# A change to a kernel

A Trainium2 kernel in raw Bass. Each change is traced through the code before it is run; then its result is given, and at the end why.

## The inputs

From the reference program:

~~~python
kernel_name = 'mk_macaron_d1_jaxref_r8_f2df39'
~~~

The reference program's inputs, by name, type and shape:

~~~text
L0_attn_x: float32 [16, 256, 128]
L0_attn_Wp: float32 [128, 32]
L0_attn_bp: float32 [32]
L0_attn_Wo: float32 [32, 128]
L0_attn_bo: float32 [128]
L0_attn_log_neg_lambdas: float32 [2, 16]
L0_attn_B_param: float32 [2, 16]
L0_attn_C_param: float32 [2, 16, 16]
L0_attn_ln_gamma: float32 [128]
L0_attn_ln_beta: float32 [128]
L0_ffn_w1_w: float32 [512, 128]
L0_ffn_w1_s: float32 [512]
L0_ffn_w2_w: float32 [512, 128]
L0_ffn_w2_s: float32 [512]
L0_ffn_h1_w: float32 [512, 512]
L0_ffn_h1_s: float32 [512]
L0_ffn_h2_w: float32 [512, 512]
L0_ffn_h2_s: float32 [512]
L0_ffn_w3_w: float32 [128, 512]
L0_ffn_w3_s: float32 [128]
~~~

## The kernel

This version passes the check below.

~~~python
import concourse.bass as bass
from concourse import mybir
from contextlib import ExitStack
f32 = mybir.dt.float32
f32r = mybir.dt.float32r
u16 = mybir.dt.uint16
i32 = mybir.dt.int32
ALU = mybir.AluOpType
ACT = mybir.ActivationFunctionType
AX = mybir.AxisListType
P = 128
BATCH, SEQ = 16, 256
TOK = 512
NT = BATCH * SEQ // TOK
SUB = TOK // P
SB = TOK // SEQ
HID = 512
KB = HID // P
CH = 32
HEADS, DH = 2, 16
EPS = 1e-5
UNITS = 2 * NT
W1, W2 = 0, HID
H1, H2 = 2 * HID, 2 * HID + KB * HID
W3 = 2 * HID + 2 * KB * HID
WCOLS = W3 + KB * P
SECTIONS = [(W1, W2), (W2, H1), (H1, H2), (H2, W3), (W3, WCOLS)]
FIRST_CHECKS = 2
CHECKS = FIRST_CHECKS + 2 + KB + 1
def b_unit(t):
    if isinstance(t, int) and t >= NT - 2:
        return UNITS - NT + t
    return t * 2 + 3
IDLE = 6
POOL_STEPS, DVE_STEPS = 14, 40
class Steps:
    def __init__(self, eng, sem):
        self.eng, self.sem, self.base, self.n = eng, sem, 0, 0
    def add(self, ins):
        self.n += 1
        ins.then_inc(self.sem, 1)
        return self.base + self.n
    def wait(self, value):
        self.eng.wait_ge(self.sem, value)
    def enter(self, i, first, per_turn):
        self.start, self.first, self.per_turn = self.base + self.n, first, per_turn
        self.base, self.n = (i - first) * per_turn + self.start, 0
    def leave(self, turns):
        assert self.n == self.per_turn, (self.n, self.per_turn)
        self.base, self.n = self.start + turns * self.per_turn, 0
class Phase:
    def __init__(self, n, start=True, finish=None, mix=None, prepare=None, norm=None, late=False, after=None,
                 stats=None):
        self.n, self.start, self.finish, self.mix, self.prepare = n, start, finish, mix, prepare
        self.norm, self.late = norm, late
        self.stats = stats
        self.after = after
HEAD_LATE = Phase(2, finish=("A", 1), mix=0, prepare=("B", 0), norm=0, late=True)
HEAD = [
    Phase(0, prepare=("A", 1), stats=2),
    Phase(1, finish=("A", 0), prepare=("A", 2)),
    HEAD_LATE,
    Phase(3, finish=("A", 2), mix=1, prepare=("A", 3), norm=1, after=HEAD_LATE, stats=3),
]
LOOP_FIRST, LOOP_END = 2, NT - 2
def loop_phases(i):
    return [
        Phase(i * 2, finish=("B", i - 2), mix=i, prepare=("B", i - 1), stats=i + 2),
        Phase(i * 2 + 1, finish=("A", i + 1), prepare=("A", i + 2), norm=i),
    ]
TAIL_LATE = Phase(2 * NT - 2, finish=("B", NT - 3), mix=NT - 1, prepare=("B", NT - 1), norm=NT - 1, late=True)
TAIL = [
    Phase(2 * NT - 4, finish=("B", NT - 4), mix=NT - 2, prepare=("B", NT - 3)),
    Phase(2 * NT - 3, finish=("A", NT - 1), prepare=("B", NT - 2), norm=NT - 2),
    TAIL_LATE,
    Phase(2 * NT - 1, finish=("B", NT - 2), after=TAIL_LATE),
    Phase(2 * NT, start=False, finish=("B", NT - 1)),
]
def tile_of(a, t):
    return a[:, t] if isinstance(t, int) else a[:, bass.ds(t, 1)].rearrange("p o s f -> p (o s) f")
def above(value, least):
    return not isinstance(value, int) or value >= least
def macaron_kernel(nc, x, weights, scales, rows, wp, cmat, wo, chan, out):
    ctx = ExitStack()
    with ctx:
        def sb(name, shape, dt=f32):
            return ctx.enter_context(nc.sbuf_tensor(name, shape, dt))
        def pb(name):
            return ctx.enter_context(nc.psum_tensor(name, [P, TOK], f32))
        def sem(name):
            return ctx.enter_context(nc.semaphore(name))
        w_raw = sb("w_raw", [P, WCOLS])
        w_hi = sb("w_hi", [P, WCOLS], f32r)
        w_lo = sb("w_lo", [P, WCOLS], f32r)
        low_half = sb("low_half", [P, 2 * HID], mybir.dt.bfloat16)
        odd_cols = sb("odd_cols", [P, CHECKS])
        odd_flag = sb("odd_flag", [1, 2], i32)
        ones_col = sb("ones_col", [P, 1])
        scale_in = sb("scale_in", [P, 5, KB])
        half_s1 = sb("half_s1", [P, KB])
        gate_s = sb("gate_s", [P, KB])
        half_s3 = sb("half_s3", [P, 1])
        row_in = sb("row_in", [P, 3, P])
        bo_bc, gamma_bc, beta_bc = (row_in[:, r, :] for r in range(3))
        bo4 = sb("bo4", [P, SUB, P])
        beta4 = sb("beta4", [P, SUB, P])
        ident = sb("ident", [P, P])
        wp_pad = sb("wp_pad", [P, SB, P])
        c_diag = sb("c_diag", [CH, SB, CH])
        wo_in = sb("wo_in", [CH, P])
        cwo = sb("cwo", [P, SB, P])
        chan_in = sb("chan_in", [SB * CH, 3])
        lam_t = sb("lam_t", [SB * CH, 1])
        lam = sb("lam", [SB * CH, SEQ])
        act_idle = sb("act_idle", [P, 1])
        pool_idle, dve_idle = sb("pool_idle", [P, IDLE]), sb("dve_idle", [P, IDLE])
        minus_half = sb("minus_half", [P, SUB])
        x_all = sb("x_all", [P, NT, SUB, P])
        x2_all = sb("x2_all", [P, NT, SUB, P])
        x1 = sb("x1", [P, SUB, P])
        x2 = sb("x2", [P, SUB, P])
        xn_a = sb("xn_a", [P, SUB, P])
        xn_b = sb("xn_b", [P, SUB, P])
        z = sb("z", [P, SUB, P])
        z_bo = sb("z_bo", [P, SUB, P])
        x1_beta = sb("x1_beta", [P, SUB, P])
        mixed = sb("mixed", [P, SUB, P])
        centred = sb("centred", [P, SUB, P])
        out_sb = sb("out_sb", [P, SUB, P])
        ln = {k: dict(stats=sb(f"stats_{k}", [P, SUB, 6]), mv=sb(f"mv_{k}", [P, SUB, 2]),
                      var=sb(f"var_{k}", [P, SUB]), neg=sb(f"neg_{k}", [P, SUB]), rstd=sb(f"rstd_{k}", [P, SUB])) for k in ("a", "z", "mix", "b")}
        xt_hi = sb("xt_hi", [P, TOK], f32r)
        xt_lo = sb("xt_lo", [P, TOK], f32r)
        z_t = sb("z_t", [P, TOK])
        tanh_g = sb("tanh_g", [P, 2, TOK])
        gate = sb("gate", [P, 2, TOK])
        h1f = sb("h1f", [P, 2, TOK])
        h1_hi = sb("h1_hi", [P, KB, TOK], f32r)
        h1_lo = sb("h1_lo", [P, KB, TOK], f32r)
        hf = sb("hf", [P, 2, TOK])
        h2_hi = sb("h2_hi", [P, KB, TOK], f32r)
        h2_lo = sb("h2_lo", [P, KB, TOK], f32r)
        h3_hi = sb("h3_hi", [P, KB, TOK], f32r)
        h3_lo = sb("h3_lo", [P, KB, TOK], f32r)
        y_t = sb("y_t", [P, TOK])
        u_in = sb("u_in", [SB * CH, SEQ])
        state = sb("state", [P, SEQ])
        ps_g = [pb(f"ps_g{j}") for j in range(2)]
        ps_u = [pb(f"ps_u{j}") for j in range(2)]
        ps_h = [pb(f"ps_h{j}") for j in range(2)]
        ps_y = pb("ps_y")
        ps_m = pb("ps_m")
        s_x = [sem(f"x_loaded{t}") for t in range(2)]
        s_xrest = sem("x_rest_loaded")
        s_w = [sem(f"weights_loaded{j}") for j in range(len(SECTIONS))]
        s_scale = sem("scales_loaded")
        s_chan = sem("channels_loaded")
        s_par = sem("params_loaded")
        s_zero = sem("zeros_written")
        s_pad = sem("padded_loaded")
        s_ident = sem("ident_ready")
        s_const = sem("dve_consts_ready")
        s_whi = sem("w_hi_ready")
        s_check = sem("weights_checked")
        s_ones = sem("ones_ready")
        s_wlo = sem("w_lo_ready")
        s_wlo_first = sem("w_lo_of_layer1_ready")
        s_oddsum = sem("odd_sum_ready")
        s_flag = sem("flag_ready")
        s_half = sem("half_scales_ready")
        s_cwo_sb = sem("cwo_ready")
        s_cwo = sem("cwo_product_ready")
        s_lam = sem("lam_tanh_ready")
        s_xn_a = sem("xn_a_ready")
        s_xn_b = sem("xn_b_ready")
        s_xt = sem("xt_transposed")
        s_xt_hi = sem("xt_hi_ready")
        s_xt_lo = sem("xt_lo_ready")
        s_l1 = sem("l1_done")
        s_tanh = sem("tanh_ready")
        s_gate = sem("gate_ready")
        s_h1f = sem("h1f_ready")
        s_h1_hi = sem("h1_hi_ready")
        s_h1_lo = sem("h1_lo_ready")
        s_hid = sem("hidden_done")
        s_hid_hi = sem("hidden_hi_ready")
        s_hid_f = sem("hidden_full_ready")
        s_hid_lo = sem("hidden_lo_ready")
        s_y = sem("y_done")
        s_y_t = sem("y_scaled")
        s_yb = sem("y_transposed")
        s_fin = sem("y_added")
        s_z_st = sem("z_stats_ready")
        s_z = sem("z_ready")
        s_zbo = sem("z_bo_ready")
        s_x1b = sem("x1_beta_ready")
        s_zt = sem("z_transposed")
        s_zt_sb = sem("z_t_ready")
        s_xp = sem("xp_done")
        s_state = sem("state_ready")
        s_mix = sem("mix_product_done")
        s_mixed = sem("mixed_ready")
        s_mix_st = sem("mix_stats_ready")
        s_mix_r = sem("mix_rstd_ready")
        s_x2 = sem("x2_ready")
        s_b_st = sem("b_stats_ready")
        s_a_st = sem("a_stats_ready")
        s_a_r = sem("a_rstd_ready")
        s_stored = sem("out_stored")
        s_dve = sem("dve_steps")
        s_pool = sem("pool_steps")
        block = ctx.enter_context(nc.Block())
        @block.sync
        def _(sp):
            sp.dma_start(x_all[:, 0], x[:, 0]).then_inc(s_x[0], 16)
            for j, (a, b) in enumerate(SECTIONS):
                sp.dma_start(w_raw[:, a:b], weights[:, a:b]).then_inc(s_w[j], 16)
            sp.dma_start(x_all[:, 1], x[:, 1]).then_inc(s_x[1], 16)
            for r in range(3):
                sp.dma_start(row_in[:, r, :], rows[r:r + 1, :].to_broadcast([P, P])).then_inc(s_par, 16)
            sp.dma_start(wo_in[:], wo).then_inc(s_par, 16)
            sp.wait_ge(s_zero, 3)
            for b in range(SB):
                sp.dma_start(wp_pad[:, b, CH * b:CH * b + CH], wp).then_inc(s_pad, 16)
                for h in range(HEADS):
                    sp.dma_start(c_diag[DH * h:DH * h + DH, b, DH * h:DH * h + DH], cmat[h]).then_inc(s_pad, 16)
            sp.dma_start(x_all[:, 2:NT], x[:, 2:NT]).then_inc(s_xrest, 16)
            def store(t):
                sp.wait_ge(s_fin, b_unit(t) + 1)
                sp.dma_start(tile_of(out, t), out_sb[:]).then_inc(s_stored, 16)
            with sp.Fori(0, NT - 2) as t:
                store(t)
            store(NT - 2)
            store(NT - 1)
            sp.wait_ge(s_stored, 16 * NT)
        N_PAR = 16 * (3 + 1)
        N_PAD = 16 * SB * (1 + HEADS)
        @block.gpsimd
        def _(pool):
            st = Steps(pool, s_pool)
            nc.gpsimd.memset(minus_half[:], -0.5).then_inc(s_zero, 1)
            v = st.add(nc.gpsimd.memset(ident[:], 0.0))
            nc.gpsimd.memset(wp_pad[:], 0.0).then_inc(s_zero, 1)
            nc.gpsimd.memset(c_diag[:], 0.0).then_inc(s_zero, 1)
            st.wait(v)
            nc.gpsimd.affine_select(out=ident[:], in_=ident[:], compare_op=ALU.not_equal, fill=1.0, base=0,
                                    pattern=[[-1, P]], channel_multiplier=1).then_inc(s_ident, 1)
            idle = [0]
            def wait_alone(semaphore, value):
                pool.wait_ge(semaphore, value)
                if not isinstance(value, int):
                    idle[0] = (idle[0] + 1) % IDLE
                    nc.gpsimd.tensor_tensor(pool_idle[:, idle[0]:idle[0] + 1], minus_half[:, 0:1],
                                            minus_half[:, 1:2], ALU.add)
            def rstd(kind):
                c = ln[kind]
                v = st.add(nc.gpsimd.tensor_scalar(c["var"][:], c["mv"][:, :, 1], EPS, None, ALU.add))
                st.wait(v)
                return nc.gpsimd.tensor_tensor(c["rstd"][:], c["var"][:], minus_half[:], ALU.pow)
            def negate_mean(kind):
                c = ln[kind]
                return nc.gpsimd.tensor_scalar(c["neg"][:], c["mv"][:, :, 0], -1.0, None, ALU.mult)
            def normalise(kind, dst, src):
                c = ln[kind]
                for s in range(SUB):
                    last = nc.gpsimd.tensor_scalar(dst[:, s, :], src[:, s, :], c["neg"][:, s:s + 1],
                                                   c["rstd"][:, s:s + 1], ALU.add, ALU.mult)
                    if s < SUB - 1:
                        st.add(last)
                return last
            def rstd_a(count):
                wait_alone(s_a_st, count)
                rstd("a").then_inc(s_a_r, 1)
            def w_to_lo(sections, signal):
                for j in sections:
                    pool.wait_ge(s_whi, j + 1)
                    for c in range(*SECTIONS[j], HID):
                        nc.gpsimd.tensor_tensor(w_lo[:, c:c + HID], w_raw[:, c:c + HID],
                                                w_hi[:, c:c + HID].bitcast(f32), ALU.subtract).then_inc(signal, 1)
            def phase(ph):
                n = ph.n
                if ph.prepare and ph.prepare[0] == "A" and above(n, 1):
                    rstd_a(ph.prepare[1] + 1)
                if ph.mix is not None and ph.after:
                    add_bo(ph.mix)
                for k in range(KB):
                    if ph.start:
                        pool.wait_ge(s_h1_hi, n * KB + k + 1)
                        if k == 0 and above(n, 1):
                            pool.wait_ge(s_hid, n * 8 - 4)
                        nc.gpsimd.tensor_tensor(h1_lo[:, k, :], h1f[:, k % 2, :], h1_hi[:, k, :].bitcast(f32),
                                                ALU.subtract).then_inc(s_h1_lo, 1)
                    if k == 1 and ph.mix is not None and not ph.after:
                        add_bo(ph.mix)
                if ph.mix is not None:
                    add_beta(ph.mix)
                if isinstance(n, int) and n == 0:
                    rstd_a(ph.prepare[1] + 1)
                if ph.norm is not None and ph.mix is None:
                    normalise_b(ph.norm)
                if isinstance(n, int) and n == 0:
                    pool.wait_ge(s_flag, 2)
                    odd = pool.value_load(odd_flag[0:1, 1:2])
                    with pool.If(odd != 0):
                        w_to_lo(range(len(SECTIONS)), s_wlo)
                if ph.mix is not None:
                    wait_alone(s_mix_st, ph.mix + 1)
                    rstd("mix").then_inc(s_mix_r, 1)
                    if ph.late:
                        normalise_b(ph.norm)
                if ph.finish and ph.finish[0] == "A":
                    t = ph.finish[1]
                    if above(t, 1):
                        pool.wait_ge(s_zt, t)
                    wait_alone(s_z_st, t + 1)
                    st.add(negate_mean("z"))
                    v = st.add(rstd("z"))
                    wait_alone(st.sem, v)
                    normalise("z", z, x1[:]).then_inc(s_z, 1)
                if ph.mix is not None and ph.norm is not None and not ph.late:
                    normalise_b(ph.norm)
            def normalise_b(t):
                if above(t, 1):
                    pool.wait_ge(s_xt, b_unit(t - 1) + 1)
                wait_alone(s_b_st, t + 1)
                st.add(negate_mean("b"))
                v = st.add(rstd("b"))
                wait_alone(st.sem, v)
                normalise("b", xn_b, x2).then_inc(s_xn_b, 1)
            def add_bo(t):
                pool.wait_ge(s_z, t + 1)
                if isinstance(t, int) and t == 0:
                    pool.wait_ge(s_const, 1)
                if above(t, 1):
                    pool.wait_ge(s_mixed, t)
                nc.gpsimd.tensor_tensor(z_bo[:], z[:], bo4[:], ALU.add).then_inc(s_zbo, 1)
            def add_beta(t):
                if above(t, 1):
                    pool.wait_ge(s_x2, t)
                nc.gpsimd.tensor_tensor(x1_beta[:], x1[:], beta4[:], ALU.add).then_inc(s_x1b, 1)
            rstd_a(1)
            pool.wait_ge(s_flag, 1)
            odd_first = pool.value_load(odd_flag[0:1, 0:1])
            with pool.If(odd_first != 0):
                w_to_lo(range(0, 2), s_wlo_first)
            for ph in HEAD:
                phase(ph)
            with pool.Fori(LOOP_FIRST, LOOP_END) as i:
                st.enter(i, LOOP_FIRST, POOL_STEPS)
                for ph in loop_phases(i):
                    phase(ph)
                st.leave(LOOP_END - LOOP_FIRST)
            for ph in TAIL:
                phase(ph)
        @block.scalar
        def _(act):
            act.dma_start(scale_in[:], scales).then_inc(s_scale, 16)
            for b in range(SB):
                act.dma_start(chan_in[CH * b:CH * b + CH, :], chan).then_inc(s_chan, 16)
            act.wait_ge(s_zero, 1)
            nc.scalar.activation(act_idle[:], minus_half[:, 0:1], ACT.Gelu).then_inc(s_lam, 1)
            def xt_to_hi(n):
                act.wait_ge(s_xt, n + 1)
                nc.scalar.activation(xt_hi[:], ps_m[:], ACT.Copy).then_inc(s_xt_hi, 1)
            def gelu_hi(q, k, scale, dst_hi):
                act.wait_ge(s_hid, q + 1)
                nc.scalar.activation(dst_hi, ps_h[k % 2][:], ACT.Gelu, scale=scale).then_inc(s_hid_hi, 1)
            def gelu_full(q, k, scale):
                if above(q, 2):
                    act.wait_ge(s_hid_lo, q - 1)
                nc.scalar.activation(hf[:, k % 2, :], ps_h[k % 2][:], ACT.Gelu, scale=scale).then_inc(s_hid_f, 1)
            def tanh(n, k):
                q = n * KB + k
                act.wait_ge(s_l1, q + 1)
                if above(q, 2):
                    act.wait_ge(s_gate, q - 1)
                nc.scalar.activation(tanh_g[:, k % 2, :], ps_g[k % 2][:], ACT.Tanh,
                                     scale=half_s1[:, k:k + 1]).then_inc(s_tanh, 1)
            def round_h1(n, k):
                act.wait_ge(s_h1f, n * KB + k + 1)
                nc.scalar.activation(h1_hi[:, k, :], h1f[:, k % 2, :], ACT.Copy).then_inc(s_h1_hi, 1)
            def gelu3_hi(n, k):
                gelu_hi(n * 8 - 4 + k, k, scale_in[:, 3, k:k + 1], h3_hi[:, k, :])
            def gelu3_full(n, k):
                gelu_full(n * 8 - 4 + k, k, scale_in[:, 3, k:k + 1])
            def gelu3(n, k):
                gelu3_hi(n, k)
                gelu3_full(n, k)
            def z_to_sbuf(t):
                act.wait_ge(s_zt, t + 1)
                nc.scalar.activation(z_t[:], ps_m[:], ACT.Copy).then_inc(s_zt_sb, 1)
            def phase(ph):
                n = ph.n
                if ph.after:
                    xt_to_hi(n)
                    gelu3(n, 0)
                    gelu3_hi(n, 1)
                    tanh(n, 0)
                    gelu3_full(n, 1)
                    tanh(n, 1)
                    round_h1(n, 0)
                    tanh(n, 2)
                    if ph.mix is not None:
                        z_to_sbuf(ph.mix)
                    round_h1(n, 1)
                    tanh(n, 3)
                    round_h1(n, 2)
                    gelu3(n, 2)
                    round_h1(n, 3)
                    gelu3(n, 3)
                elif ph.start and ph.finish:
                    tanh(n, 0)
                    tanh(n, 1)
                    round_h1(n, 0)
                    gelu3(n, 0)
                    round_h1(n, 1)
                    tanh(n, 2)
                    if ph.mix is not None:
                        z_to_sbuf(ph.mix)
                    gelu3(n, 1)
                    tanh(n, 3)
                    round_h1(n, 2)
                    gelu3(n, 2)
                    round_h1(n, 3)
                    gelu3(n, 3)
                elif ph.start:
                    tanh(n, 0)
                    check_weights(H2, H2 + HID, 3)
                    tanh(n, 1)
                    round_h1(n, 0)
                    tanh(n, 2)
                    check_weights(H2 + HID, H2 + 2 * HID, 3)
                    round_h1(n, 1)
                    tanh(n, 3)
                    check_weights(H2 + 2 * HID, H2 + 3 * HID, 3)
                    round_h1(n, 2)
                    check_weights(H2 + 3 * HID, W3, 3)
                    check_weights(W3, WCOLS, 4)
                    round_h1(n, 3)
                else:
                    for k in range(KB):
                        gelu3(n, k)
                if ph.start:
                    for k in range(KB):
                        gelu_hi(n * 8 + k, k, scale_in[:, 2, k:k + 1], h2_hi[:, k, :])
                        gelu_full(n * 8 + k, k, scale_in[:, 2, k:k + 1])
                        if k == 1 and ph.finish:
                            scale_y(n)
                        if k == 1 and ph.prepare and not ph.late:
                            xt_to_hi(n + 1)
                else:
                    scale_y(n)
            def scale_y(n):
                act.wait_ge(s_y, n)
                nc.scalar.activation(y_t[:], ps_y[:], ACT.Copy, scale=half_s3[:]).then_inc(s_y_t, 1)
            def check_weights(a, b, section):
                act.wait_ge(s_w[section], 16)
                low = w_raw[:, a:b].bitcast(u16).rearrange("p (n two) -> p n two", two=2)[:, :, 0]
                at = checks[0]
                checks[0] += 1
                nc.scalar.activation(low_half[:, 0:b - a], low, ACT.Copy,
                                     accum_out=odd_cols[:, at:at + 1]).then_inc(s_check, 1)
                act.wait_ge(s_check, at + 1)
            checks = [0]
            check_weights(W1, W2, 0)
            check_weights(W2, H1, 1)
            act.wait_ge(s_chan, 16 * SB)
            nc.scalar.activation(lam_t[:], chan_in[:, 0:1], ACT.Tanh, scale=0.5).then_inc(s_lam, 1)
            xt_to_hi(0)
            for c in range(H1, H2, 2 * HID):
                check_weights(c, c + 2 * HID, 2)
            act.wait_ge(s_half, 1)
            for ph in HEAD:
                phase(ph)
            with act.Fori(LOOP_FIRST, LOOP_END) as i:
                for ph in loop_phases(i):
                    phase(ph)
            for ph in TAIL:
                phase(ph)
        @block.vector
        def _(dve):
            st = Steps(dve, s_dve)
            idle = [0]
            def wait_alone(semaphore, value):
                dve.wait_ge(semaphore, value)
                if not isinstance(value, int):
                    idle[0] = (idle[0] + 1) % IDLE
                    nc.vector.memset(dve_idle[:, idle[0]:idle[0] + 1], 0.0)
            def layer_stats(kind, src, first_wait=None):
                for s in range(SUB):
                    v = st.add(nc.vector.bn_stats(ln[kind]["stats"][:, s, :], src(s)))
                wait_alone(st.sem, v)
                for s in range(SUB):
                    last = nc.vector.bn_aggr(ln[kind]["mv"][:, s, :], ln[kind]["stats"][:, s, :])
                    if s < SUB - 1:
                        st.add(last)
                return last
            def stats_a(t):
                src = tile_of(x_all, t)
                layer_stats("a", lambda s: src[:, s, :]).then_inc(s_a_st, 1)
            def next_stats_a(t):
                dve.wait_ge(s_xrest, 16)
                stats_a(t)
            def normalise_a(t):
                dve.wait_ge(s_a_r, t + 1)
                dve.wait_ge(s_a_st, t + 1)
                src = tile_of(x_all, t)
                for s in range(SUB):
                    last = nc.vector.tensor_scalar(xn_a[:, s, :], src[:, s, :], ln["a"]["mv"][:, s, 0:1],
                                                   ln["a"]["rstd"][:, s:s + 1], ALU.subtract, ALU.mult)
                    if s < SUB - 1:
                        st.add(last)
                last.then_inc(s_xn_a, 1)
            def xt_to_lo(n):
                dve.wait_ge(s_xt_hi, n + 1)
                nc.vector.tensor_tensor(xt_lo[:], ps_m[:], xt_hi[:].bitcast(f32), ALU.subtract).then_inc(s_xt_lo, 1)
            def hidden_lo(q, k, hi, lo):
                dve.wait_ge(s_hid_f, q + 1)
                nc.vector.tensor_tensor(lo, hf[:, k % 2, :], hi.bitcast(f32), ALU.subtract).then_inc(s_hid_lo, 1)
            def recur(t):
                dve.wait_ge(s_xp, t + 1)
                v = st.add(nc.vector.tensor_scalar(u_in[:], ps_m[0:SB * CH, 0:SEQ], chan_in[:, 2:3], chan_in[:, 1:2],
                                                   ALU.add, ALU.mult))
                st.wait(v)
                nc.vector.tensor_tensor_scan(state[0:SB * CH, :], lam[:], u_in[:], 0.0, ALU.mult,
                                             ALU.add).then_inc(s_state, 1)
            def mixer_sum(t):
                dve.wait_ge(s_mix, t + 1)
                dve.wait_ge(s_zbo, t + 1)
                nc.vector.tensor_tensor(mixed[:], ps_m[:].rearrange("p (s f) -> p s f", s=SUB), z_bo[:],
                                        ALU.add).then_inc(s_mixed, 1)
                dve.wait_ge(s_mixed, t + 1)
                layer_stats("mix", lambda s: mixed[:, s, :]).then_inc(s_mix_st, 1)
            def mixer_norm(t):
                dve.wait_ge(s_mix_r, t + 1)
                dve.wait_ge(s_mix_st, t + 1)
                for s in range(SUB):
                    v = st.add(nc.vector.scalar_tensor_tensor(
                        out=centred[:, s, :], in0=mixed[:, s, :], scalar=ln["mix"]["mv"][:, s, 0:1], in1=gamma_bc,
                        op0=ALU.subtract, op1=ALU.mult))
                dve.wait_ge(s_x1b, t + 1)
                st.wait(v)
                if above(t, 1):
                    dve.wait_ge(s_xn_b, t)
                for s in range(SUB):
                    last = nc.vector.scalar_tensor_tensor(
                        out=x2[:, s, :], in0=centred[:, s, :], scalar=ln["mix"]["rstd"][:, s:s + 1],
                        in1=x1_beta[:, s, :], op0=ALU.mult, op1=ALU.add)
                    if s < SUB - 1:
                        st.add(last)
                last.then_inc(s_x2, 1)
            def b_stats(t):
                dve.wait_ge(s_x2, t + 1)
                layer_stats("b", lambda s: x2[:, s, :]).then_inc(s_b_st, 1)
                st.add(nc.vector.tensor_copy(tile_of(x2_all, t), x2[:]))
            def finish(kind, t, n):
                dve.wait_ge(s_yb, n)
                y = ps_y[:].rearrange("p (s f) -> p s f", s=SUB)
                if kind == "A":
                    if above(t, 1):
                        dve.wait_ge(s_x1b, t)
                    nc.vector.tensor_tensor(x1[:], y, tile_of(x_all, t), ALU.add).then_inc(s_fin, 1)
                else:
                    if above(t, 1):
                        dve.wait_ge(s_stored, t * 16)
                    nc.vector.tensor_tensor(out_sb[:], y, tile_of(x2_all, t), ALU.add).then_inc(s_fin, 1)
            def finish_stats(n):
                dve.wait_ge(s_fin, n)
                layer_stats("z", lambda s: x1[:, s, :]).then_inc(s_z_st, 1)
            def gated(n, k):
                q = n * KB + k
                dve.wait_ge(s_tanh, q + 1)
                nc.vector.scalar_tensor_tensor(
                    out=gate[:, k % 2, :], in0=tanh_g[:, k % 2, :], scalar=1.0, in1=ps_g[k % 2][:],
                    op0=ALU.add, op1=ALU.mult).then_inc(s_gate, 1)
                dve.wait_ge(s_gate, q + 1)
                if above(q, 2):
                    dve.wait_ge(s_h1_hi, q - 1)
                    dve.wait_ge(s_h1_lo, q - 1)
                nc.vector.scalar_tensor_tensor(
                    out=h1f[:, k % 2, :], in0=ps_u[k % 2][:], scalar=gate_s[:, k:k + 1], in1=gate[:, k % 2, :],
                    op0=ALU.mult, op1=ALU.mult).then_inc(s_h1f, 1)
            def lo3(n, k):
                hidden_lo(n * 8 - 4 + k, k, h3_hi[:, k, :], h3_lo[:, k, :])
            def lo2(n, k):
                hidden_lo(n * 8 + k, k, h2_hi[:, k, :], h2_lo[:, k, :])
            def round_weights(a, b, section):
                dve.wait_ge(s_w[section], 16)
                return nc.vector.tensor_copy(w_hi[:, a:b], w_raw[:, a:b])
            def make_flag(f, checks):
                dve.wait_ge(s_oddsum, f + 1)
                nc.vector.tensor_reduce(odd_flag[:, f:f + 1], ps_y[0:1, 0:checks], AX.X,
                                        ALU.max).then_inc(s_flag, 1)
            def phase(ph):
                n = ph.n
                prepare_a = ph.prepare[1] if ph.prepare and ph.prepare[0] == "A" else None
                if ph.start and ph.finish:
                    if ph.after:
                        if ph.stats is not None:
                            next_stats_a(ph.stats)
                        xt_to_lo(n)
                        lo3(n, 0)
                    gated(n, 0)
                    gated(n, 1)
                    if ph.after:
                        lo3(n, 1)
                    else:
                        lo3(n, 0)
                    gated(n, 2)
                    gated(n, 3)
                    if ph.mix is not None:
                        recur(ph.mix)
                    if not ph.after:
                        lo3(n, 1)
                    if ph.mix is None and ph.norm is not None:
                        b_stats(ph.norm)
                    lo3(n, 2)
                    if ph.mix is not None:
                        mixer_sum(ph.mix)
                    lo3(n, 3)
                elif ph.start:
                    st.add(round_weights(H2, H2 + 2 * HID, 3))
                    gated(n, 0)
                    gated(n, 1)
                    st.add(round_weights(H2 + 2 * HID, H2 + 3 * HID, 3))
                    gated(n, 2)
                    dve.wait_ge(s_cwo, 1)
                    for b in range(SB):
                        rows_b = slice(CH * b, CH * b + CH)
                        last = nc.vector.tensor_copy(cwo[rows_b, b, :], ps_y[rows_b, 0:P])
                        if b < SB - 1:
                            st.add(last)
                    last.then_inc(s_cwo_sb, 1)
                    gated(n, 3)
                    round_weights(H2 + 3 * HID, W3, 3).then_inc(s_whi, 1)
                    round_weights(W3, WCOLS, 4).then_inc(s_whi, 1)
                    make_flag(1, CHECKS)
                    dve.wait_ge(s_x[1], 16)
                    stats_a(1)
                    normalise_a(prepare_a)
                    dve.wait_ge(s_par, N_PAR)
                    st.add(nc.vector.tensor_copy(bo4[:], bo_bc.unsqueeze(1).broadcast_to([P, SUB, P])))
                    nc.vector.tensor_copy(beta4[:], beta_bc.unsqueeze(1).broadcast_to([P, SUB, P])).then_inc(s_const, 1)
                else:
                    for k in range(KB):
                        lo3(n, k)
                if ph.start:
                    lo2(n, 0)
                    if prepare_a is not None and ph.finish:
                        normalise_a(prepare_a)
                    if ph.mix is not None:
                        mixer_norm(ph.mix)
                        if ph.late:
                            b_stats(ph.norm)
                    lo2(n, 1)
                    if ph.prepare and not ph.late:
                        xt_to_lo(n + 1)
                    if ph.stats is not None and not ph.after:
                        next_stats_a(ph.stats)
                    if ph.finish and ph.finish[0] == "A" and not ph.late:
                        finish(*ph.finish, n)
                        finish_stats(n)
                        lo2(n, 2)
                    else:
                        lo2(n, 2)
                        if ph.finish:
                            finish(*ph.finish, n)
                    if ph.mix is not None and ph.norm is not None and not ph.late:
                        b_stats(ph.norm)
                    lo2(n, 3)
                    if ph.finish and ph.finish[0] == "A" and ph.late:
                        finish_stats(n)
                else:
                    finish(*ph.finish, n)
            st.add(nc.vector.memset(ones_col[:], 1.0))
            st.add(nc.vector.memset(state[:], 0.0))
            st.add(nc.vector.memset(cwo[:], 0.0))
            nc.vector.memset(lam[:], 1.0).then_inc(s_ones, 1)
            dve.wait_ge(s_scale, 16)
            v = st.add(nc.vector.tensor_scalar(half_s1[:], scale_in[:, 0, :], 0.5, None, ALU.mult))
            nc.vector.tensor_scalar(half_s3[:], scale_in[:, 4, 0:1], 0.5, None, ALU.mult).then_inc(s_half, 1)
            st.wait(v)
            st.add(nc.vector.tensor_tensor(gate_s[:], half_s1[:], scale_in[:, 1, :], ALU.mult))
            dve.wait_ge(s_x[0], 16)
            stats_a(0)
            round_weights(W1, W2, 0).then_inc(s_whi, 1)
            round_weights(W2, H1, 1).then_inc(s_whi, 1)
            make_flag(0, FIRST_CHECKS)
            normalise_a(0)
            xt_to_lo(0)
            round_weights(H1, H2, 2).then_inc(s_whi, 1)
            dve.wait_ge(s_lam, 2)
            v = st.add(nc.vector.tensor_scalar(lam_t[:], lam_t[:], 0.5, 0.5, ALU.mult, ALU.add))
            st.wait(v)
            st.add(nc.vector.tensor_scalar(lam[:], lam[:], lam_t[:], None, ALU.mult))
            for ph in HEAD:
                phase(ph)
            with dve.Fori(LOOP_FIRST, LOOP_END) as i:
                st.enter(i, LOOP_FIRST, DVE_STEPS)
                for ph in loop_phases(i):
                    phase(ph)
                st.leave(LOOP_END - LOOP_FIRST)
            for ph in TAIL:
                phase(ph)
        @block.tensor
        def _(pe):
            def transpose4(dst, src):
                for s in range(SUB):
                    last = nc.tensor.transpose(dst[:, s * P:(s + 1) * P], src(s), ident[:])
                return last
            def product(dst, wcol, hi, lo, first, final, exact, lo_wait=None):
                w = w_hi[:, wcol:wcol + P]
                nc.tensor.matmul(dst, w, hi, start=first, stop=False)
                if not exact:
                    nc.tensor.matmul(dst, w_lo[:, wcol:wcol + P], hi, start=False, stop=False)
                if lo_wait:
                    pe.wait_ge(*lo_wait)
                last = nc.tensor.matmul(dst, w, lo, start=False, stop=final and exact)
                if not exact:
                    last = nc.tensor.matmul(dst, w_lo[:, wcol:wcol + P], lo, start=False, stop=final)
                return last
            def transpose_input(n, src, ready, count):
                pe.wait_ge(ready, count)
                transpose4(ps_m, lambda s: src[:, s, :]).then_inc(s_xt, 1)
            def layer1(n, k, exact):
                q = n * KB + k
                if k == 0:
                    pe.wait_ge(s_xt_hi, n + 1)
                if above(q, 2):
                    pe.wait_ge(s_gate, q - 1)
                product(ps_g[k % 2][:], W1 + k * P, xt_hi[:], xt_lo[:], True, True, exact,
                        (s_xt_lo, n + 1) if k == 0 else None)
                if above(q, 2):
                    pe.wait_ge(s_h1f, q - 1)
                product(ps_u[k % 2][:], W2 + k * P, xt_hi[:], xt_lo[:], True, True, exact).then_inc(s_l1, 1)
            def hidden(q, k, w0, hi, lo, hi_at, lo_at, exact):
                if above(q, 2):
                    pe.wait_ge(s_hid_f, q - 1)
                for j in range(KB):
                    if k == 0:
                        pe.wait_ge(hi_at[0], hi_at[1] + j + 1)
                    last = product(ps_h[k % 2][:], w0 + j * HID + k * P, hi[:, j, :], lo[:, j, :],
                                   j == 0, j == KB - 1, exact,
                                   (lo_at[0], lo_at[1] + j + 1) if k == 0 else None)
                last.then_inc(s_hid, 1)
            def last_layer(n, exact):
                if above(n, 2):
                    pe.wait_ge(s_fin, n - 1)
                for j in range(KB):
                    pe.wait_ge(s_hid_hi, n * 8 - 3 + j)
                    last = product(ps_y[:], W3 + j * P, h3_hi[:, j, :], h3_lo[:, j, :], j == 0, j == KB - 1, exact,
                                   (s_hid_lo, n * 8 - 3 + j))
                last.then_inc(s_y, 1)
            def transpose_y(n):
                pe.wait_ge(s_y_t, n)
                transpose4(ps_y, lambda s: y_t[:, s * P:(s + 1) * P]).then_inc(s_yb, 1)
            def z_transpose(t):
                pe.wait_ge(s_z, t + 1)
                transpose4(ps_m, lambda s: z[:, s, :]).then_inc(s_zt, 1)
            def project(t):
                pe.wait_ge(s_zt_sb, t + 1)
                for b in range(SB):
                    last = nc.tensor.matmul(ps_m[:, 0:SEQ], wp_pad[:, b, :], z_t[:, b * SEQ:(b + 1) * SEQ],
                                            start=b == 0, stop=b == SB - 1)
                last.then_inc(s_xp, 1)
            def mix_out(t):
                pe.wait_ge(s_state, t + 1)
                dst = ps_m[:].rearrange("p (b h f) -> p b h f", b=SB, h=SUB // SB)
                for h in range(SUB // SB):
                    last = nc.tensor.matmul(dst[:, :, h, :], state[:, h * P:(h + 1) * P], cwo[:],
                                            start=h == 0, stop=h == SUB // SB - 1, skip_group_check=True)
                last.then_inc(s_mix, 1)
            def prepare(ph):
                kind, t = ph.prepare
                if ph.mix is not None:
                    pe.wait_ge(s_mixed, ph.mix + 1)
                if kind == "A":
                    transpose_input(ph.n + 1, xn_a, s_xn_a, t + 1)
                else:
                    transpose_input(ph.n + 1, xn_b, s_xn_b, t + 1)
            def layer3(n, k, exact):
                hidden(n * 8 - 4 + k, k, H2, h2_hi, h2_lo, (s_hid_hi, n * 8 - 8), (s_hid_lo, n * 8 - 8), exact)
            def first_half(ph, exact):
                n = ph.n
                if ph.after:
                    layer3(n, 0, exact)
                    prepare(ph.after)
                    layer3(n, 1, exact)
                    layer1(n, 0, exact)
                    layer1(n, 1, exact)
                    if ph.mix is not None:
                        z_transpose(ph.mix)
                    layer1(n, 2, exact)
                    layer1(n, 3, exact)
                    layer3(n, 2, exact)
                    if ph.mix is not None:
                        project(ph.mix)
                    layer3(n, 3, exact)
                    if ph.mix is not None:
                        mix_out(ph.mix)
                elif ph.start and ph.finish:
                    layer1(n, 0, exact)
                    layer1(n, 1, exact)
                    layer3(n, 0, exact)
                    layer1(n, 2, exact)
                    if ph.mix is not None:
                        z_transpose(ph.mix)
                    layer3(n, 1, exact)
                    layer1(n, 3, exact)
                    layer3(n, 2, exact)
                    if ph.mix is not None:
                        project(ph.mix)
                    layer3(n, 3, exact)
                    if ph.mix is not None:
                        mix_out(ph.mix)
                else:
                    for k in range(KB):
                        if ph.start:
                            layer1(n, k, exact)
                        else:
                            layer3(n, k, exact)
            def second_half(ph, exact):
                n = ph.n
                if not ph.start:
                    last_layer(n, exact)
                    transpose_y(n)
                    return
                for k in range(KB):
                    hidden(n * 8 + k, k, H1, h1_hi, h1_lo, (s_h1_hi, n * KB), (s_h1_lo, n * KB), exact)
                    if k == 1 and ph.finish:
                        last_layer(n, exact)
                    if ph.prepare and k == 1 and not ph.late:
                        prepare(ph)
                    if k == 2 and ph.finish:
                        transpose_y(n)
            def phase(ph, exact):
                first_half(ph, exact)
                second_half(ph, exact)
            def all_phases(exact):
                second_half(HEAD[0], exact)
                for ph in HEAD[1:]:
                    phase(ph, exact)
                with pe.Fori(LOOP_FIRST, LOOP_END) as i:
                    for ph in loop_phases(i):
                        phase(ph, exact)
                for ph in TAIL:
                    phase(ph, exact)
            def sum_checks(checks):
                pe.wait_ge(s_check, checks)
                nc.tensor.matmul(ps_y[0:1, 0:checks], ones_col[:], odd_cols[:, 0:checks], start=True,
                                 stop=True).then_inc(s_oddsum, 1)
            pe.wait_ge(s_ones, 1)
            sum_checks(FIRST_CHECKS)
            pe.wait_ge(s_ident, 1)
            transpose_input(0, xn_a, s_xn_a, 1)
            pe.wait_ge(s_whi, 2)
            pe.wait_ge(s_flag, 1)
            odd_first = pe.value_load(odd_flag[0:1, 0:1])
            with pe.If(odd_first == 0):
                first_half(HEAD[0], exact=True)
            with pe.Else():
                pe.wait_ge(s_wlo_first, 2)
                first_half(HEAD[0], exact=False)
            pe.wait_ge(s_pad, N_PAD)
            pe.wait_ge(s_par, N_PAR)
            nc.tensor.matmul(ps_y[0:SB * CH, 0:P], c_diag[:].rearrange("k b d -> k (b d)"), wo_in[:], start=True,
                             stop=True).then_inc(s_cwo, 1)
            pe.wait_ge(s_cwo_sb, 1)
            sum_checks(CHECKS)
            pe.wait_ge(s_flag, 2)
            pe.wait_ge(s_whi, len(SECTIONS))
            odd = pe.value_load(odd_flag[0:1, 1:2])
            with pe.If(odd == 0):
                all_phases(exact=True)
            with pe.Else():
                pe.wait_ge(s_wlo, WCOLS // HID)
                all_phases(exact=False)
_OUT = ((P, NT, SUB, P), "float32")
def kernel(L0_attn_x, L0_attn_Wp, L0_attn_bp, L0_attn_Wo, L0_attn_bo, L0_attn_log_neg_lambdas, L0_attn_B_param,
           L0_attn_C_param, L0_attn_ln_gamma, L0_attn_ln_beta, L0_ffn_w1_w, L0_ffn_w1_s, L0_ffn_w2_w, L0_ffn_w2_s,
           L0_ffn_h1_w, L0_ffn_h1_s, L0_ffn_h2_w, L0_ffn_h2_s, L0_ffn_w3_w, L0_ffn_w3_s):
    import numpy as np
    import concourse.bacc as bacc
    from concourse.bass_utils import run_bass_kernel_spmd
    def blocks(w):
        w = np.asarray(w)
        o, i = w.shape
        return w.T.reshape(i // P, P, o).transpose(1, 0, 2).reshape(P, -1)
    def column(s):
        s = np.asarray(s).reshape(-1, P).T
        return np.concatenate([s, np.zeros((P, KB - s.shape[1]), s.dtype)], 1)
    arrays = {
        "x": np.asarray(L0_attn_x).reshape(NT, SUB, P, P).transpose(2, 0, 1, 3),
        "weights": np.concatenate([blocks(w) for w in (L0_ffn_w1_w, L0_ffn_w2_w, L0_ffn_h1_w, L0_ffn_h2_w,
                                                       L0_ffn_w3_w)], 1),
        "scales": np.stack([column(s) for s in (L0_ffn_w1_s, L0_ffn_w2_s, L0_ffn_h1_s, L0_ffn_h2_s,
                                                L0_ffn_w3_s)], 1),
        "rows": np.stack([np.asarray(v) for v in (L0_attn_bo, L0_attn_ln_gamma, L0_attn_ln_beta)]),
        "wp": np.asarray(L0_attn_Wp),
        "cmat": np.asarray(L0_attn_C_param),
        "wo": np.asarray(L0_attn_Wo),
        "chan": np.stack([np.asarray(v).reshape(-1) for v in (L0_attn_log_neg_lambdas, L0_attn_B_param,
                                                              L0_attn_bp)], 1),
    }
    nc = bacc.Bacc("TRN2", target_bir_lowering=False, num_devices=1)
    ins = {}
    aps = []
    for name, a in arrays.items():
        a = np.ascontiguousarray(a)
        ins[f"in_{name}"] = a
        aps.append(nc.dram_tensor(f"in_{name}", a.shape, mybir.dt.from_np(a.dtype), kind="ExternalInput").ap())
    out = nc.dram_tensor("out", _OUT[0], mybir.dt.from_np(np.dtype(_OUT[1])), kind="ExternalOutput").ap()
    macaron_kernel(nc, *aps, out)
    r = run_bass_kernel_spmd(nc, [ins], core_ids=[0])
    got = r.results[0]["out"]
    return got.transpose(1, 2, 0, 3).reshape(BATCH, SEQ, P)
~~~

## The check

Each version is built for the chip and then run in the instruction-level simulator with its race detector on. The run must end, and the outputs must be finite and agree with the reference within bounds. A version can fail by a data race, a semaphore race, a deadlock, NaN or inf, wrong values, a read of memory that it has not written, or a refusal by the build. The simulator fills memory that was never written with NaN and refuses most reads of bytes that still belong to an earlier tile. The race detector takes semaphore waits and drains, with what follows from them, as order. Queue order serves between TensorE's matmuls and transposes, except in the row-tile case below; on another engine it does not order a compute instruction's write after an earlier compute instruction's read, whatever the distance. It also counts as data races, when nothing orders them, two engines on one PSUM bank and 32-partition quadrant, reads included; two matmuls from different row tiles of one tiling mode into one bank and quadrant; and two Pool instructions in which different Q7 cores both read or both write the same 16 partitions, the cores being counted from each operand's start partition. A wait on an engine's compute instruction covers its earlier compute instructions. Most reads of SBUF or PSUM bytes last written under another tensor's name are refused, padding included.

## Change 1, to the kernel above

~~~diff
--- before.py
+++ after.py
@@ -31,6 +31,9 @@
     if isinstance(t, int) and t >= NT - 2:
         return UNITS - NT + t
     return t * 2 + 3
+HALVES = 2
+HALF = TOK // HALVES
+LAST = 2 * NT * 8 - 4
 IDLE = 6
 POOL_STEPS, DVE_STEPS = 14, 40
 class Steps:
@@ -74,8 +77,9 @@
     Phase(2 * NT - 3, finish=("A", NT - 1), prepare=("B", NT - 2), norm=NT - 2),
     TAIL_LATE,
     Phase(2 * NT - 1, finish=("B", NT - 2), after=TAIL_LATE),
-    Phase(2 * NT, start=False, finish=("B", NT - 1)),
 ]
+def half_of(h):
+    return slice(h * HALF, (h + 1) * HALF)
 def tile_of(a, t):
     return a[:, t] if isinstance(t, int) else a[:, bass.ds(t, 1)].rearrange("p o s f -> p (o s) f")
 def above(value, least):
@@ -150,6 +154,8 @@
         ps_h = [pb(f"ps_h{j}") for j in range(2)]
         ps_y = pb("ps_y")
         ps_m = pb("ps_m")
+        ps_last = ps_h + ps_g + ps_u + ps_h
+        ps_last_y = [ps_y, ps_m]
         s_x = [sem(f"x_loaded{t}") for t in range(2)]
         s_xrest = sem("x_rest_loaded")
         s_w = [sem(f"weights_loaded{j}") for j in range(len(SECTIONS))]
@@ -231,8 +237,11 @@
             with sp.Fori(0, NT - 2) as t:
                 store(t)
             store(NT - 2)
-            store(NT - 1)
-            sp.wait_ge(s_stored, 16 * NT)
+            for h in range(HALVES):
+                sp.wait_ge(s_fin, UNITS + h)
+                blocks = slice(h * SUB // HALVES, (h + 1) * SUB // HALVES)
+                sp.dma_start(out[:, NT - 1, blocks], out_sb[:, blocks]).then_inc(s_stored, 16)
+            sp.wait_ge(s_stored, 16 * (NT - 1 + HALVES))
         N_PAR = 16 * (3 + 1)
         N_PAD = 16 * SB * (1 + HEADS)
         @block.gpsimd
@@ -437,9 +446,6 @@
                     check_weights(H2 + 3 * HID, W3, 3)
                     check_weights(W3, WCOLS, 4)
                     round_h1(n, 3)
-                else:
-                    for k in range(KB):
-                        gelu3(n, k)
                 if ph.start:
                     for k in range(KB):
                         gelu_hi(n * 8 + k, k, scale_in[:, 2, k:k + 1], h2_hi[:, k, :])
@@ -448,8 +454,20 @@
                             scale_y(n)
                         if k == 1 and ph.prepare and not ph.late:
                             xt_to_hi(n + 1)
-                else:
-                    scale_y(n)
+            def last_phase():
+                for h in range(HALVES):
+                    for k in range(KB):
+                        q, b = h * KB + k, half_of(h)
+                        act.wait_ge(s_hid, LAST + q + 1)
+                        nc.scalar.activation(h3_hi[:, k, b], ps_last[q][:, b], ACT.Gelu,
+                                             scale=scale_in[:, 3, k:k + 1]).then_inc(s_hid_hi, 1)
+                        act.wait_ge(s_hid_lo, LAST + q - 1)
+                        nc.scalar.activation(hf[:, k % 2, b], ps_last[q][:, b], ACT.Gelu,
+                                             scale=scale_in[:, 3, k:k + 1]).then_inc(s_hid_f, 1)
+                for h in range(HALVES):
+                    act.wait_ge(s_y, UNITS + h)
+                    nc.scalar.activation(y_t[:, half_of(h)], ps_last_y[h][:, half_of(h)], ACT.Copy,
+                                         scale=half_s3[:]).then_inc(s_y_t, 1)
             def scale_y(n):
                 act.wait_ge(s_y, n)
                 nc.scalar.activation(y_t[:], ps_y[:], ACT.Copy, scale=half_s3[:]).then_inc(s_y_t, 1)
@@ -477,6 +495,7 @@
                     phase(ph)
             for ph in TAIL:
                 phase(ph)
+            last_phase()
         @block.vector
         def _(dve):
             st = Steps(dve, s_dve)
@@ -641,9 +660,6 @@
                     dve.wait_ge(s_par, N_PAR)
                     st.add(nc.vector.tensor_copy(bo4[:], bo_bc.unsqueeze(1).broadcast_to([P, SUB, P])))
                     nc.vector.tensor_copy(beta4[:], beta_bc.unsqueeze(1).broadcast_to([P, SUB, P])).then_inc(s_const, 1)
-                else:
-                    for k in range(KB):
-                        lo3(n, k)
                 if ph.start:
                     lo2(n, 0)
                     if prepare_a is not None and ph.finish:
@@ -670,8 +686,19 @@
                     lo2(n, 3)
                     if ph.finish and ph.finish[0] == "A" and ph.late:
                         finish_stats(n)
-                else:
-                    finish(*ph.finish, n)
+            def last_phase():
+                for h in range(HALVES):
+                    for k in range(KB):
+                        b = half_of(h)
+                        dve.wait_ge(s_hid_f, LAST + h * KB + k + 1)
+                        nc.vector.tensor_tensor(h3_lo[:, k, b], hf[:, k % 2, b], h3_hi[:, k, b].bitcast(f32),
+                                                ALU.subtract).then_inc(s_hid_lo, 1)
+                dve.wait_ge(s_stored, (NT - 1) * 16)
+                for h in range(HALVES):
+                    blocks = slice(h * SUB // HALVES, (h + 1) * SUB // HALVES)
+                    dve.wait_ge(s_yb, UNITS + h)
+                    nc.vector.tensor_tensor(out_sb[:, blocks], ps_last_y[h][:, half_of(h)].rearrange("p (s f) -> p s f", f=P),
+                                            x2_all[:, NT - 1, blocks], ALU.add).then_inc(s_fin, 1)
             st.add(nc.vector.memset(ones_col[:], 1.0))
             st.add(nc.vector.memset(state[:], 0.0))
             st.add(nc.vector.memset(cwo[:], 0.0))
@@ -702,6 +729,7 @@
                 st.leave(LOOP_END - LOOP_FIRST)
             for ph in TAIL:
                 phase(ph)
+            last_phase()
         @block.tensor
         def _(pe):
             def transpose4(dst, src):
@@ -815,16 +843,9 @@
                         mix_out(ph.mix)
                 else:
                     for k in range(KB):
-                        if ph.start:
-                            layer1(n, k, exact)
-                        else:
-                            layer3(n, k, exact)
+                        layer1(n, k, exact)
             def second_half(ph, exact):
                 n = ph.n
-                if not ph.start:
-                    last_layer(n, exact)
-                    transpose_y(n)
-                    return
                 for k in range(KB):
                     hidden(n * 8 + k, k, H1, h1_hi, h1_lo, (s_h1_hi, n * KB), (s_h1_lo, n * KB), exact)
                     if k == 1 and ph.finish:
@@ -836,6 +857,37 @@
             def phase(ph, exact):
                 first_half(ph, exact)
                 second_half(ph, exact)
+            def last_phase(exact):
+                for h in range(HALVES):
+                    b = half_of(h)
+                    for js in ((range(KB - 1), range(KB - 1, KB)) if h == 0 else (range(KB),)):
+                        for k in range(KB):
+                            q = h * KB + k
+                            if js[0] == 0:
+                                if ps_last[q] in ps_h:
+                                    pe.wait_ge(s_hid_f, LAST + k - 1)
+                                else:
+                                    pe.wait_ge(s_h1f, UNITS * KB)
+                            for j in js:
+                                pe.wait_ge(s_hid_hi, LAST - KB + j + 1)
+                                last = product(ps_last[q][:, b], H2 + j * HID + k * P, h2_hi[:, j, b], h2_lo[:, j, b],
+                                               j == 0, j == KB - 1, exact,
+                                               (s_hid_lo, LAST - KB + j + 1))
+                            if js[-1] == KB - 1:
+                                last.then_inc(s_hid, 1)
+                pe.wait_ge(s_fin, UNITS - 1)
+                for h in range(HALVES):
+                    b = half_of(h)
+                    for j in range(KB):
+                        pe.wait_ge(s_hid_hi, LAST + h * KB + j + 1)
+                        last = product(ps_last_y[h][:, b], W3 + j * P, h3_hi[:, j, b], h3_lo[:, j, b], j == 0, j == KB - 1,
+                                       exact, (s_hid_lo, LAST + h * KB + j + 1))
+                    last.then_inc(s_y, 1)
+                for h in range(HALVES):
+                    pe.wait_ge(s_y_t, UNITS + h)
+                    for c in range(h * HALF, (h + 1) * HALF, P):
+                        last = nc.tensor.transpose(ps_last_y[h][:, c:c + P], y_t[:, c:c + P], ident[:])
+                    last.then_inc(s_yb, 1)
             def all_phases(exact):
                 second_half(HEAD[0], exact)
                 for ph in HEAD[1:]:
@@ -845,6 +897,7 @@
                         phase(ph, exact)
                 for ph in TAIL:
                     phase(ph, exact)
+                last_phase(exact)
             def sum_checks(checks):
                 pe.wait_ge(s_check, checks)
                 nc.tensor.matmul(ps_y[0:1, 0:checks], ones_col[:], odd_cols[:, 0:checks], start=True,
~~~

### Trace

1. The hunks, in order.
 - Constants: `HALVES`=2, `HALF`=256, `LAST`=2·8·8−4=124 (NT=8, UNITS=16, KB=4).
 - `TAIL` loses its n=16 phase; `half_of` gives columns 0:256 and 256:512.
 - `ps_last` = [h0,h1,g0,g1,u0,u1,h0,h1]; `ps_last_y` = [ps_y, ps_m].
 - SP: the last store becomes two, on `s_fin` 16 and 17, with the end wait at 144.
 - ACT: the `else` branches go; `last_phase` touches `h3_hi`, `hf`, `y_t`, `s_hid_hi`, `s_hid_f`, `s_y_t`.
 - DVE: the same removal; `last_phase` touches `h3_lo`, `out_sb`, `s_hid_lo`, `s_fin`.
 - PE: the same; `last_phase` touches all eight banks, `s_hid`, `s_y`, `s_yb`.

2. Counts on entry. Layer-3 and layer-2 steps are numbered n*8−4+k and n*8+k, so phase 15 ends at q=123 and `s_hid`, `s_hid_hi`, `s_hid_f`, `s_hid_lo` all end at 124. `s_y`, `s_y_t`, `s_yb` and `s_fin` are raised once in each of phases 1 to 15, so each stands at 15. `s_h1f` ends at 16·4=64, and `s_xt` at 16. The pool does nothing in the removed phase: `ph.start` is false, its finish is "B", and mix and norm are None. No pool or DVE step counter loses a trip.

3. PE, half 0. The tuple is `(range(3), range(3, 4))`. For k=0 the wait is `s_hid_f` 123, and for k=1 it is 124. Bank h0 was last filled by q=122, whose full gelu gives 123; h1 by q=123, giving 124. Does g0 have every reader covered at k=2? The wait is `s_h1f` 64. The gate multiply of (15,2) read g0 on DVE after `s_tanh`, and `h1f` came later on the same engine after `s_gate`. Both the ACT read and the DVE read therefore precede 64. The same holds for g1 and for the u banks, whose last reader raises `s_h1f` itself.

4. Interleaved groups. During half 0 four groups are open, with j=0..2 issued for every k before j=3. A second `first_mm` in one bank would clear another group's bits, as the Trainium skill's PSUM page states. The groups lie in h0, h1, g0, g1, which are four distinct banks, so no start touches an open group. The j=3 products carry start False and stop only at the final one. Operands: `h2_hi[:, j, b]` waits for `s_hid_hi` 120+j+1 and `h2_lo` for `s_hid_lo` 120+j+1, which are the layer-2 steps 120..123 of phase 15. The increments come at `js[-1] == KB - 1`, so `s_hid` goes 125..128 for q=0..3.

5. PE, half 1. q=4 and 5 go to u0 and u1 columns 256:512 after `s_h1f` 64. q=6 reuses h0: `LAST + k - 1` with k=2 gives 125. That is the full gelu of q=0, the second of its two reads of h0. q=7 waits 126, the full gelu of q=1. The start there clears bits of the whole bank, but h0's first half is both finished and read. Increments are 129..132, in q order.

6. Can that wait for 125 close a cycle? ACT q=0 needs `s_hid` 125, given in half 0 before PE stops, and `s_hid_lo` 123, given by DVE in phase 15. DVE enters its own `last_phase` without depending on half 1. There is no cycle.

7. ACT, per q. It waits `s_hid` 125+q, then writes `h3_hi[:, k, b]`. The earlier reader of `h3_hi` on PE is `last_layer(15)`, issued before any of these matmuls; MATMULs complete in program order by the tensor engine page, so 125 covers it. DVE's earlier read for q≤119 is covered by the chain through `s_hid_lo` 120+ that PE waited on. For `hf`, slot k%2: q=0 waits 123 (reader 122 done), q=2 waits 125 (reader q=0), q=4 waits 127 and q=7 waits 130. Each covers the reader two steps before.

8. DVE, per q. It waits `s_hid_f` 125+q, which follows both ACT writes. It writes `h3_lo[:, k, b]`; the old PE reader is behind `s_hid` 125, which ACT waited for. It raises `s_hid_lo` 125..132. The operands are SBUF fp32 views of 256 columns with equal shapes.

9. Last layer on PE. `s_fin` 15 frees ps_y, since DVE's finish of phase 15 was its reader, and ACT's `scale_y(15)` came before the transposes that finish waited for. The new bank user is ps_m for h=1: which readers remain? Its last filling is the transpose for unit 15, in phase 15's `prepare(ph.after)`; phase 15 has no mix and no prepare of its own. ACT and DVE read it in `xt_to_hi(15)` and `xt_to_lo(15)`, and `layer1(15,0)` on PE waits `s_xt_hi` 16 and `s_xt_lo` 16. ps_m is free. Inputs: `s_hid_hi` and `s_hid_lo` at 125..128 for h=0 and 129..132 for h=1, matching steps 7 and 8. `s_y` becomes 16, then 17.

10. Scaling and transposing. ACT waits `s_y` 16 and 17. `y_t` was last read by `transpose_y(15)`, earlier on PE than `s_y` 16. PE then waits `s_y_t` 16 and transposes columns 0 and 128 into ps_y; at 17 it does 256 and 384 into ps_m. While PE writes ps_y, ACT may read ps_m; while PE writes ps_m, DVE may read ps_y. These are different banks, and before each write the other engine's read of that bank is complete. `s_yb` goes 16, 17.

11. Output. DVE waits `s_stored` 112 = 7·16. Only stores 0..6 can have been issued, because the next store waits for `s_fin` 16, which DVE raises afterwards. So no other increment can meet 112. Does store 6 happen at all? It waits `b_unit(6)+1` = 15, already reached. h=0 writes `out_sb[:, 0:2]` from ps_y columns 0:256, which rearrange with f=128 to [128,2,128]; h=1 writes blocks 2:4 from ps_m columns 256:512. `x2_all[:, 7, blocks]` was copied in `b_stats(7)` at phase 14. `s_yb` 16 follows PE waits on later DVE increments, so that copy is complete.

12. SP. It waits 16 then 17 on `s_fin`, storing `out[:, 7, 0:2]` and then `[2:4]`. DVE's second write is to other blocks than the DMA in flight reads. The total is 16·9=144, matching `16 * (NT - 1 + HALVES)`.

13. Names and remnants. `half_of` is at module level, and each engine's `last_phase` is defined before its call. On PE it is called inside `all_phases` in both arms, and for `exact=False` the last matmul takes `stop`. `ps_last[q] in ps_h` compares handles; the tensor's equality is not printed, and identity settles the h cases. PE `first_half`'s `else` is now reached only by HEAD[0], whose steps are all layer 1. No allocation grows.

14. Weighing. No fault was found. The riskiest new access is the second-half last layer writing ps_m, closed by `layer1`'s waits on `s_xt_hi` and `s_xt_lo` at 16; next is the reuse of h0 and h1, closed by `pe.wait_ge(s_hid_f, LAST + k - 1)`. The forecast is that the version passes.

Verdict before the run: it passes the check (chance of passing: 95 in 100).

### Result

The version passed the check.

## Why change 1 passed

A near version failed with a data race:

~~~text
PsumBankConflict: PSUM bank conflict (core 0): Activation READ(ps_y) and the earlier PE WRITE(ps_y) both use PSUM bank 6, partitions 0-31, and nothing orders them: the earlier instruction is PE instruction #1636 and engine Activation is only synchronized with PE instructions through #1631.
Prior Instruction I-3851 :  PE Matmult wait:S[hidden_hi_ready]>=131 out=[dt.float32@ps_y_set+256:[[512, 128], [1, 256]]] in=[dt.float32r@h3_hi_set+1280:[[2048, 128], [1, 256]], dt.float32r@w_hi_set+5376:[[5632, 128], [1, 128]]] start_tensor_calc=False stop_tensor_calc=False tile_size=(128, 128) tile_position=(0, 0) 
[cut]
~~~

From that version to this one:

~~~diff
--- before.py
+++ after.py
@@ -156,4 +156,5 @@
         ps_m = pb("ps_m")
         ps_last = ps_h + ps_g + ps_u + ps_h
+        ps_last_y = [ps_y, ps_m]
         s_x = [sem(f"x_loaded{t}") for t in range(2)]
         s_xrest = sem("x_rest_loaded")
@@ -466,5 +467,5 @@
                 for h in range(HALVES):
                     act.wait_ge(s_y, UNITS + h)
-                    nc.scalar.activation(y_t[:, half_of(h)], ps_y[:, half_of(h)], ACT.Copy,
+                    nc.scalar.activation(y_t[:, half_of(h)], ps_last_y[h][:, half_of(h)], ACT.Copy,
                                          scale=half_s3[:]).then_inc(s_y_t, 1)
             def scale_y(n):
@@ -697,5 +698,5 @@
                     blocks = slice(h * SUB // HALVES, (h + 1) * SUB // HALVES)
                     dve.wait_ge(s_yb, UNITS + h)
-                    nc.vector.tensor_tensor(out_sb[:, blocks], ps_y[:, half_of(h)].rearrange("p (s f) -> p s f", f=P),
+                    nc.vector.tensor_tensor(out_sb[:, blocks], ps_last_y[h][:, half_of(h)].rearrange("p (s f) -> p s f", f=P),
                                             x2_all[:, NT - 1, blocks], ALU.add).then_inc(s_fin, 1)
             st.add(nc.vector.memset(ones_col[:], 1.0))
@@ -880,5 +881,5 @@
                     for j in range(KB):
                         pe.wait_ge(s_hid_hi, LAST + h * KB + j + 1)
-                        last = product(ps_y[:, b], W3 + j * P, h3_hi[:, j, b], h3_lo[:, j, b], j == 0, j == KB - 1,
+                        last = product(ps_last_y[h][:, b], W3 + j * P, h3_hi[:, j, b], h3_lo[:, j, b], j == 0, j == KB - 1,
                                        exact, (s_hid_lo, LAST + h * KB + j + 1))
                     last.then_inc(s_y, 1)
@@ -886,5 +887,5 @@
                     pe.wait_ge(s_y_t, UNITS + h)
                     for c in range(h * HALF, (h + 1) * HALF, P):
-                        last = nc.tensor.transpose(ps_y[:, c:c + P], y_t[:, c:c + P], ident[:])
+                        last = nc.tensor.transpose(ps_last_y[h][:, c:c + P], y_t[:, c:c + P], ident[:])
                     last.then_inc(s_yb, 1)
             def all_phases(exact):
~~~

The easiest place to break is the tail of `last_phase`. After `act.wait_ge(s_y, UNITS + h)` with h=0, ACT reads half 0 of the output product while PE is already issuing half 1. What keeps that right is `ps_last_y = [ps_y, ps_m]`, used as `ps_last_y[h][:, b]` in PE's last layer: half 1 goes to `ps_m`, so the two engines are in different banks.

The near version put both halves in `ps_y`, in disjoint columns. Its message pairs ACT's read of `ps_y` with PE instruction #1636, writing `ps_y` from column 256 with `hidden_hi_ready` >= 131. That value is 124+4+2+1, so it is half 1, j=2. ACT was synchronized only through #1631, five earlier. That fits `s_y` on the last matmul of half 0 (likely) and two matmuls for each j.

The rule is bank times quadrant, not address, stated by the check and the PSUM page of the Trainium skill. That page measures such overlaps on disjoint columns raising `PSUM_COLLISION`.

The later transposes and DVE reads moved to `ps_last_y[h]` too. `ps_m` is free by then: its last readers raised `s_xt_hi` and `s_xt_lo` to 16, which `layer1` in phase 15 waits for.

On a chip. No chip run of this version is shown, and a pass in the simulator leaves that open.

The trace in hindsight. The forecast was right. Steps 9 and 10 decided it: `ps_m` is free before half 1, and the halves are in different banks.

Recounted: entry counts 124, 15, 64 and 16; waits 123, 124, 125 and 126; `s_stored` 7·16=112 and 9·16=144.

There is one gap. Step 10 tests the banks only during the transposes, not ACT's read of `ps_y` during PE's half-1 matmuls, which is the pair in the near version's message. The same bank split closes it.

Step 13 left handle equality in `ps_last[q] in ps_h` open, as the code for it is not printed; the passing run settles that doubt.

To carry over. When a product is cut into column halves so that one engine reads the first while TensorE writes the second, check that the halves lie in different PSUM banks, and that the newly borrowed bank's last readers are waited for; disjoint columns of one bank and quadrant still conflict.
